# A change to a kernel

A Trainium2 kernel in Tile for eight cores. Each change is traced through the code before it is run; then its result is given, and at the end why.

## The inputs

From the reference program:

~~~python
kernel_name = 'mk_prb_d1_jaxref_r8_12c2d6'
~~~

The reference program's inputs, by name, type and shape, before any split over the cores:

~~~text
L0_attn_hidden_states: bfloat16 [4, 512, 512]
L0_attn_Wq: bfloat16 [4096, 512]
L0_attn_Wk: bfloat16 [1024, 512]
L0_attn_Wv: bfloat16 [1024, 512]
L0_attn_Wo: bfloat16 [512, 4096]
L0_attn_Wg: bfloat16 [4096, 512]
L0_attn_Win: bfloat16 [32, 512]
L0_attn_dt_bias: bfloat16 [32]
L0_attn_A_log_bias: bfloat16 [32]
L0_attn_gnorm_w: bfloat16 [128]
L0_ffn_router_w: bfloat16 [512, 16]
L0_ffn_router_b: bfloat16 [16]
L0_ffn_router_bias: bfloat16 [16]
L0_ffn_ew1: bfloat16 [16, 512, 128]
L0_ffn_eb1: bfloat16 [16, 128]
L0_ffn_ew2: bfloat16 [16, 512, 128]
L0_ffn_eb2: bfloat16 [16, 128]
L0_ffn_ew3: bfloat16 [16, 128, 512]
L0_ffn_eb3: bfloat16 [16, 512]
L0_ffn_sw1: bfloat16 [512, 256]
L0_ffn_sb1: bfloat16 [256]
L0_ffn_sw2: bfloat16 [512, 256]
L0_ffn_sb2: bfloat16 [256]
L0_ffn_sw3: bfloat16 [256, 512]
L0_ffn_sb3: bfloat16 [512]
~~~

## The kernel

This version passes the check below.

~~~python
import ml_dtypes
import numpy as np
import concourse.bass as bass
from concourse import mybir
from concourse.libnrt import PhysicalAddress
from concourse.replica_groups import get_dma_mask_from_physical, logical_to_physical_core_id
BF = mybir.dt.bfloat16
F32 = mybir.dt.float32
ALU = mybir.AluOpType
ACT = mybir.ActivationFunctionType
AX = mybir.AxisListType
GROUP = [list(range(8))]
def input_shard_spec():
    seq = ("core_a", "core_b")
    a = "L0_attn_"
    f = "L0_ffn_"
    return {
        a + "hidden_states": (seq, None, None),
        a + "Wq": ("hbm", None),
        a + "Wk": ("hbm", None),
        a + "Wv": ("hbm", None),
        a + "Wg": ("hbm", None),
        a + "Win": ("hbm", None),
        a + "dt_bias": ("hbm",),
        a + "A_log_bias": ("hbm",),
        a + "Wo": (None, "hbm"),
        f + "ew1": ("hbm", None, None),
        f + "ew2": ("hbm", None, None),
        f + "ew3": ("hbm", None, None),
        f + "eb1": ("hbm", None),
        f + "eb2": ("hbm", None),
        f + "eb3": ("hbm", None),
        f + "sw1": (None, "hbm"),
        f + "sw2": (None, "hbm"),
        f + "sb1": ("hbm",),
        f + "sb2": ("hbm",),
        f + "sw3": ("hbm", None),
    }
def _tables():
    inv = 1.0 / 10000.0 ** (np.arange(0, 128, 2, dtype=np.float32) / 128)
    ang = np.arange(512, dtype=np.float32)[None, :] * inv[:, None]
    cos = np.concatenate([np.cos(ang), np.cos(ang)], 0)
    sin = np.concatenate([np.sin(ang), -np.sin(ang)], 0)
    ident = np.eye(128, dtype=np.float32)
    ones = np.ones((128, 128), np.float32)
    mask = np.where(np.arange(128)[None, :] >= np.arange(128)[:, None], 0.0, -1e30).astype(np.float32)
    hot = np.zeros((128, 16, 16), np.float32)
    for h in range(16):
        hot[:, h, h] = 1.0 / 128
    sel = np.zeros((128, 16, 128), np.float32)
    for h in range(16):
        for r in (h, 32 + h, 64 + h):
            sel[r, h, :] = 1.0
    ca = np.concatenate([ident, ones, mask, hot.reshape(128, -1)], 1)
    cb = np.concatenate([cos, sin], 1)
    return [t.astype(ml_dtypes.bfloat16) for t in (ca, cb, sel.reshape(128, -1))] + [ident]
def kernel(tc, ins, outs):
    nc = tc.nc
    out = outs[0]
    I = {k.replace("L0_attn_", "").replace("L0_ffn_", ""): v for k, v in ins.items()}
    ca_np, cb_np, sel_np, id_np = _tables()
    ca_d = nc.inline_tensor(ca_np, name="ca_tab")
    cb_d = nc.inline_tensor(cb_np, name="cb_tab")
    sel_d = nc.inline_tensor(sel_np, name="sel_tab")
    id_d = nc.inline_tensor(id_np, name="id_tab")
    pid = nc.sync.partition_id()
    half = pid % 2
    NOSYNC = mybir.DependencyInfo(mybir.DependencyClass.NoSync, mybir.DependencyReason.DATA)
    sp_last = [None]
    def sp(ins_):
        if sp_last[0] is not None:
            tc.add_manual_dep(ins_.ins, sp_last[0].ins.name, NOSYNC, reason="sp order")
        sp_last[0] = ins_
        return ins_
    phase = {"ln": [], "silu": [], "ln2": []}
    def act(ph, *a, **k):
        ins_ = nc.scalar.activation(*a, **k)
        if ph == "silu":
            prev = phase["ln"] if not phase["silu"] else phase["silu"][:1]
        elif ph == "ln2":
            prev = phase["silu"] if not phase["ln2"] else phase["ln2"][:1]
        else:
            prev = phase["ln"][:1]
        for p in prev:
            tc.add_manual_dep(ins_.ins, p.ins.name, NOSYNC, reason="act table order")
        phase[ph].append(ins_)
        return ins_
    with (
        tc.tile_pool(name="const", bufs=1) as cp,
        tc.tile_pool(name="ov", bufs=1) as ov,
        tc.tile_pool(name="work", bufs=2) as wp,
        tc.tile_pool(name="psmm", bufs=3, space=bass.MemoryType.PSUM) as pmm,
        tc.tile_pool(name="pssc", bufs=2, space=bass.MemoryType.PSUM) as psc,
        tc.tile_pool(name="psy", bufs=2, space=bass.MemoryType.PSUM) as psy,
        tc.tile_pool(name="pso", bufs=1, space=bass.MemoryType.PSUM) as pso,
    ):
        def mm_tile(dt=F32, shape=(128, 512)):
            return pmm.tile(list(shape), dt, tag="mm", name="mm")
        x = cp.tile([128, 4, 512], BF, name="x")
        xv = I["hidden_states"][0].rearrange("(t p) d -> p t d", p=128)
        nc.scalar.dma_start(out=x[:, 0:2], in_=xv[:, 0:2])
        nc.gpsimd.dma_start(out=x[:, 2:4], in_=xv[:, 2:4])
        eps = cp.tile([128, 1], F32, name="eps")
        nc.vector.memset(eps[:], 1e-5)
        warm = cp.tile([128, 512], BF, name="warm")
        nc.vector.memset(warm[:], 0.0)
        wps = pso.tile([128, 512], F32, tag="o", name="wps")
        for i in range(16):
            nc.tensor.matmul(wps[:], warm[:, 0:128], warm[:], start=True, stop=True)
        ca = cp.tile([128, 640], BF, name="ca")
        nc.scalar.dma_start(out=ca[:], in_=ca_d[:, :])
        ld0 = nc.scalar.preload_act_table_set("natural_log_exp_and_others")
        phase["ln"].append(ld0)
        ident, ones, mask = (ca[:, 128 * i:128 * i + 128] for i in range(3))
        hot = ca[:, 384:640].rearrange("p (h m) -> p h m", h=16)
        WinT = cp.tile([128, 4, 16], BF, name="WinT")
        sp(nc.sync.dma_start_transpose(out=WinT[:], in_=I["Win"][:, :]))
        WkT = ov.tile([128, 4, 512], BF, name="WkT", offset=40960)
        sp(nc.sync.dma_start_transpose(out=WkT[:], in_=I["Wk"][:, :]))
        cb = cp.tile([128, 1024], BF, name="cb")
        nc.gpsimd.dma_start(out=cb[:], in_=cb_d[:, :])
        cosT, sinS = cb[:, 0:512], cb[:, 512:1024]
        idf = cp.tile([128, 128], F32, name="idf")
        nc.gpsimd.dma_start(out=idf[:], in_=id_d[:, :])
        dtb = cp.tile([16, 2], BF, name="dtb")
        nc.gpsimd.dma_start(out=dtb[:, 0:1], in_=I["dt_bias"][:].unsqueeze(1))
        nc.gpsimd.dma_start(out=dtb[:, 1:2], in_=I["A_log_bias"][:].unsqueeze(1))
        sel = cp.tile([128, 2048], BF, name="sel")
        nc.gpsimd.dma_start(out=sel[:], in_=sel_d[:, :])
        sel3 = sel[:].rearrange("p (h j) -> p h j", h=16)
        rw = cp.tile([128, 4, 16], BF, name="rw")
        nc.gpsimd.dma_start(out=rw[:], in_=I["router_w"][:, :].rearrange("(k p) e -> p k e", p=128))
        rb = cp.tile([128, 2, 16], BF, name="rb")
        nc.gpsimd.dma_start(out=rb[:, 0, :], in_=I["router_b"][:].partition_broadcast(128))
        nc.gpsimd.dma_start(out=rb[:, 1, :], in_=I["router_bias"][:].partition_broadcast(128))
        xT = ov.tile([128, 4, 512], BF, name="xT", offset=36864)
        sp(nc.sync.dma_start_transpose(out=xT[:], in_=I["hidden_states"][0]))
        WvT = ov.tile([128, 4, 512], BF, name="WvT", offset=45056)
        sp(nc.sync.dma_start_transpose(out=WvT[:], in_=I["Wv"][:, :]))
        WqT = []
        WgT = []
        WoT = []
        def load_t(lst, name, g, pool, src, **k):
            t = pool.tile([128, 4, 512], BF, name=f"{name}{g}", **k)
            sp(nc.sync.dma_start_transpose(out=t[:], in_=src))
            lst.append(t)
        for g in range(4):
            load_t(WqT, "WqT", g, ov, I["Wq"][g * 512:(g + 1) * 512, :], offset=g * 4096)
        w1 = ov.tile([128, 9, 4, 128], BF, name="w1", offset=61440)
        w2 = ov.tile([128, 9, 4, 128], BF, name="w2", offset=70656)
        w3 = cp.tile([128, 9, 512], BF, name="w3")
        for t, s in ((w1, "sw1"), (w2, "sw2")):
            sp(nc.sync.dma_start(out=t[:, 8], in_=I[s][:, :].rearrange("(k p) i -> p k i", p=128)))
        sp(nc.sync.dma_start(out=w3[:, 8], in_=I["sw3"][:, :]))
        for t, e in ((w1, "ew1"),):
            sp(nc.sync.dma_start(out=t[:, 0:8].rearrange("p e k i -> p (e k) i"),
                                 in_=I[e][:, :, :].rearrange("e (k p) i -> p (e k) i", p=128)))
        for t, e in ((w2, "ew2"),):
            sp(nc.sync.dma_start(out=t[:, 0:8].rearrange("p e k i -> p (e k) i"),
                                 in_=I[e][:, :, :].rearrange("e (k p) i -> p (e k) i", p=128)))
        sp(nc.sync.dma_start(out=w3[:, 0:8], in_=I["ew3"][:, :, :].rearrange("e i d -> i e d")))
        brow = cp.tile([19, 128], BF, name="brow")
        nc.gpsimd.dma_start(out=brow[0:8, :], in_=I["eb1"][:, :])
        nc.gpsimd.dma_start(out=brow[8:9, :], in_=I["sb1"][:].unsqueeze(0))
        nc.gpsimd.dma_start(out=brow[9:17, :], in_=I["eb2"][:, :])
        nc.gpsimd.dma_start(out=brow[17:18, :], in_=I["sb2"][:].unsqueeze(0))
        nc.gpsimd.dma_start(out=brow[18:19, :], in_=I["gnorm_w"][:].unsqueeze(0))
        eb3a = cp.tile([9, 512], BF, name="eb3a")
        nc.gpsimd.dma_start(out=eb3a[0:8, :], in_=I["eb3"][:, :])
        nc.gpsimd.dma_start(out=eb3a[8:9, :], in_=I["sb3"][:].unsqueeze(0))
        G3 = cp.tile([96, 512], BF, name="G3")
        nc.vector.memset(G3[:], 0.0)
        gl = cp.tile([9, 512], BF, name="gl")
        nc.vector.memset(gl[:], 0.5)
        st = cp.tile([128, 4, 6], F32, name="st")
        mv = cp.tile([128, 4, 2], F32, name="mv")
        rs = cp.tile([128, 4], F32, name="rs")
        nm = cp.tile([128, 4], F32, name="nm")
        nmr = cp.tile([128, 4], F32, name="nmr")
        xn = ov.tile([128, 4, 512], BF, name="xn", offset=32768)
        xnT = cp.tile([128, 4, 512], BF, name="xnT")
        for t in range(4):
            nc.vector.bn_stats(out=st[:, t], in_=x[:, t])
            nc.vector.bn_aggr(out=mv[:, t], in_=st[:, t])
            if t % 2 == 1:
                ts = slice(t - 1, t + 1)
                act("ln", rs[:, ts], mv[:, ts, 1], ACT.Ln, bias=eps[:, 0:1])
                act("ln", rs[:, ts], rs[:, ts], ACT.Exp, scale=-0.5)
                nc.vector.tensor_scalar(out=nm[:, ts], in0=mv[:, ts, 0], scalar1=-1.0, scalar2=None, op0=ALU.mult)
                nc.vector.tensor_tensor(out=nmr[:, ts], in0=nm[:, ts], in1=rs[:, ts], op=ALU.mult)
                for tt in (t - 1, t):
                    nc.vector.tensor_scalar(out=xn[:, tt], in0=x[:, tt], scalar1=rs[:, tt:tt + 1], scalar2=nmr[:, tt:tt + 1], op0=ALU.mult, op1=ALU.add)
                for tt in (t - 1, t):
                    tp = mm_tile(BF, (128, 4, 128))
                    for k in range(4):
                        nc.tensor.transpose(tp[:, k], xn[:, tt, k * 128:(k + 1) * 128], ident)
                    nc.vector.tensor_copy(out=xnT[:, :, tt * 128:(tt + 1) * 128], in_=tp[:])
        def proj(ps, lhs, rhs):
            for k in range(4):
                nc.tensor.matmul(ps, lhs(k), rhs(k), start=(k == 0), stop=(k == 3))
        zp = psy.tile([16, 512], F32, tag="y", name="zp")
        proj(zp[:], lambda k: WinT[:, k, :], lambda k: xnT[:, k, :])
        z = ov.tile([16, 512], F32, name="z", offset=49152)
        dtbf = cp.tile([16, 2], F32, name="dtbf")
        nc.vector.tensor_copy(out=dtbf[:], in_=dtb[:])
        nA = cp.tile([16, 1], F32, name="nA")
        act("ln", nA[:], dtbf[:, 1:2], ACT.Exp)
        nc.vector.tensor_scalar(out=z[:], in0=zp[:], scalar1=dtbf[:, 0:1], scalar2=None, op0=ALU.add)
        za = ov.tile([16, 512], F32, name="za", offset=51200)
        nc.vector.scalar_tensor_tensor(out=za[:], in0=z[:], scalar=-1.0, in1=z[:], op0=ALU.mult, op1=ALU.min)
        act("ln", za[:], za[:], ACT.Exp)
        act("ln", za[:], za[:], ACT.Ln, bias=1.0)
        dt = ov.tile([16, 512], F32, name="dt", offset=53248)
        nc.vector.scalar_tensor_tensor(out=dt[:], in0=z[:], scalar=0.0, in1=za[:], op0=ALU.max, op1=ALU.add)
        gg = z
        nc.vector.tensor_scalar(out=gg[:], in0=dt[:], scalar1=nA[:, 0:1], scalar2=-1.0, op0=ALU.mult, op1=ALU.mult)
        rst = ov.tile([16, 4, 128], F32, name="rst", offset=55296)
        nc.vector.memset(rst[:], 1.0)
        nc.vector.memset(rst[:, :, 0:1], 0.0)
        G = ov.tile([16, 512], F32, name="G", offset=57344)
        nc.vector.tensor_tensor_scan(out=G[:], data0=rst[:].rearrange("p a b -> p (a b)"), data1=gg[:], initial=0.0, op0=ALU.mult, op1=ALU.add)
        ld = za
        nc.vector.tensor_scalar(out=ld[:], in0=dt[:], scalar1=1e-30, scalar2=None, op0=ALU.max)
        act("ln", ld[:], ld[:], ACT.Ln)
        nc.vector.tensor_tensor(out=ld[:], in0=ld[:], in1=G[:], op=ALU.subtract)
        ldp = psy.tile([128, 4, 16], F32, tag="y", name="ldp")
        for c in range(4):
            nc.tensor.transpose(ldp[:, c], ld[:, c * 128:(c + 1) * 128], idf[0:16, 0:16])
        nG = cp.tile([128, 4, 16], F32, name="nG")
        nc.vector.tensor_copy(out=nG[:], in_=ldp[:])
        Gr = ov.tile([16, 512], F32, name="Gr", offset=59392)
        nc.vector.tensor_copy(out=G3[0:16, :], in_=G[:])
        nc.vector.tensor_tensor(out=Gr[:], in0=G[:], in1=G3[0:16, :], op=ALU.subtract)
        nc.vector.tensor_copy(out=G3[32:48, :], in_=Gr[:])
        Gm = cp.tile([16, 512], BF, name="Gm")
        nc.vector.tensor_copy(out=Gm[:], in_=Gr[:])
        nc.vector.tensor_tensor(out=Gr[:], in0=Gr[:], in1=Gm[:], op=ALU.subtract)
        nc.vector.tensor_copy(out=G3[64:80, :], in_=Gr[:])
        eg16 = cp.tile([16, 512], BF, name="eg16")
        act("ln", eg16[:], G[:], ACT.Exp)
        egd = nc.dram_tensor("eg_dram", [16, 512], BF)
        sp(nc.sync.dma_start(out=egd[:, :], in_=eg16[:]))
        eG = ov.tile([128, 16, 384], BF, name="eG", offset=32768)
        def rope(ps, dst, adder):
            nc.scalar.activation(dst, ps[:], ACT.Copy)
            t1 = wp.tile([128, 512], BF, name="t1", tag="t1")
            nc.vector.tensor_tensor(out=t1[:], in0=dst, in1=cosT, op=ALU.mult)
            t2 = wp.tile([128, 512], BF, name="t2", tag="t2")
            nc.vector.tensor_tensor(out=t2[0:64], in0=dst[64:128], in1=sinS[64:128], op=ALU.mult)
            nc.vector.tensor_tensor(out=t2[64:128], in0=dst[0:64], in1=sinS[0:64], op=ALU.mult)
            adder.tensor_tensor(out=dst, in0=t1[:], in1=t2[:], op=ALU.add)
        kT = cp.tile([128, 4, 512], BF, name="kT")
        ktok = cp.tile([128, 4, 3, 128], BF, name="ktok")
        vt = cp.tile([128, 4, 512], BF, name="vt")
        for g in range(4):
            ps = mm_tile()
            proj(ps[:], lambda k: WkT[:, k, g * 128:(g + 1) * 128], lambda k: xnT[:, k, :])
            rope(ps, kT[:, g, :], nc.vector)
        for t in range(4):
            ps = mm_tile()
            proj(ps[:], lambda k: xnT[:, k, t * 128:(t + 1) * 128], lambda k: WvT[:, k, :])
            nc.scalar.activation(vt[:, t], ps[:], ACT.Copy)
        lg = psy.tile([128, 4, 16], F32, tag="y", name="lg")
        for t in range(4):
            proj(lg[:, t], lambda k: xT[:, k, t * 128:(t + 1) * 128], lambda k: rw[:, k, :])
        csp = psy.tile([128, 16], F32, tag="y", name="csp")
        proj(csp[:], lambda k: ones, lambda k: rw[:, k, :])
        cs = cp.tile([128, 16], F32, name="cs")
        nc.vector.tensor_copy(out=cs[:], in_=csp[:])
        L = cp.tile([128, 4, 16], F32, name="L")
        rbf = cp.tile([128, 2, 16], F32, name="rbf")
        nc.vector.tensor_copy(out=rbf[:], in_=rb[:])
        for t in range(4):
            nc.vector.scalar_tensor_tensor(out=L[:, t], in0=cs[:], scalar=nm[:, t:t + 1], in1=lg[:, t], op0=ALU.mult, op1=ALU.add)
            nc.vector.scalar_tensor_tensor(out=L[:, t], in0=L[:, t], scalar=rs[:, t:t + 1], in1=rbf[:, 0], op0=ALU.mult, op1=ALU.add)
        r4 = cp.tile([128, 4], F32, name="r4")
        nc.vector.tensor_reduce(out=r4[:], in_=L[:], axis=AX.X, op=ALU.max)
        bc4 = lambda t: t.unsqueeze(2).to_broadcast([128, 4, 16])
        nc.vector.tensor_tensor(out=L[:], in0=L[:], in1=bc4(r4[:]), op=ALU.subtract)
        act("ln", L[:], L[:], ACT.Exp)
        nc.vector.tensor_reduce(out=r4[:], in_=L[:], axis=AX.X, op=ALU.add)
        nc.vector.reciprocal(out=r4[:], in_=r4[:])
        S = cp.tile([128, 4, 16], F32, name="S")
        nc.vector.tensor_tensor(out=S[:], in0=L[:], in1=bc4(r4[:]), op=ALU.mult)
        nc.vector.tensor_tensor(out=S[:], in0=S[:], in1=rbf[:, 1].unsqueeze(1).to_broadcast([128, 4, 16]), op=ALU.add)
        gm = cp.tile([128, 4, 4], F32, name="gm")
        nc.vector.tensor_reduce(out=gm[:], in_=S[:].rearrange("p t (g e) -> p (t g) e", g=4), axis=AX.X, op=ALU.max)
        mx = cp.tile([128, 4, 2], F32, name="mx")
        mn = cp.tile([128, 4, 2], F32, name="mn")
        nc.vector.tensor_tensor(out=mx[:], in0=gm[:, :, 0:2], in1=gm[:, :, 2:4], op=ALU.max)
        nc.vector.tensor_tensor(out=mn[:], in0=gm[:, :, 0:2], in1=gm[:, :, 2:4], op=ALU.min)
        th = cp.tile([128, 4, 2], F32, name="th")
        nc.vector.tensor_tensor(out=th[:, :, 0], in0=mx[:, :, 0], in1=mx[:, :, 1], op=ALU.min)
        nc.vector.tensor_tensor(out=th[:, :, 1], in0=mn[:, :, 0], in1=mn[:, :, 1], op=ALU.max)
        nc.vector.tensor_tensor(out=th[:, :, 0], in0=th[:, :, 0], in1=th[:, :, 1], op=ALU.max)
        kp = cp.tile([128, 4, 4], F32, name="kp")
        nc.vector.tensor_tensor(out=kp[:], in0=gm[:], in1=th[:, :, 0:1].to_broadcast([128, 4, 4]), op=ALU.is_lt)
        nc.vector.tensor_scalar(out=kp[:], in0=kp[:], scalar1=-1e30, scalar2=None, op0=ALU.mult)
        Sm = cp.tile([128, 4, 16], F32, name="Sm")
        nc.vector.tensor_tensor(out=Sm[:].rearrange("p t (g e) -> p (t g) e", g=4), in0=S[:].rearrange("p t (g e) -> p (t g) e", g=4),
                                in1=kp[:].rearrange("p t g -> p (t g)").unsqueeze(2).to_broadcast([128, 16, 4]), op=ALU.add)
        m8 = cp.tile([128, 4, 8], F32, name="m8")
        for t in range(4):
            nc.vector.max(out=m8[:, t], in_=Sm[:, t])
        nc.vector.tensor_tensor(out=Sm[:], in0=Sm[:], in1=m8[:, :, 1:2].to_broadcast([128, 4, 16]), op=ALU.is_ge)
        nc.vector.tensor_tensor(out=S[:], in0=S[:], in1=Sm[:], op=ALU.mult)
        gp = psy.tile([16, 512], F32, tag="y", name="gp")
        for t in range(4):
            nc.tensor.transpose(gp[:, t * 128:(t + 1) * 128], S[:, t], idf[:])
        gT = cp.tile([16, 512], BF, name="gT")
        nc.vector.tensor_copy(out=gT[:], in_=gp[:])
        gd = nc.dram_tensor("gate_dram", [16, 512], BF)
        sp(nc.sync.dma_start(out=gd[:, :], in_=gT[:]))
        sp(nc.sync.dma_start(out=gl[0:8, :], in_=gd[bass.ds(half * 8, 8), :]))
        gb = ov.tile([128, 8, 512], BF, name="gb", offset=45056)
        sp(nc.sync.dma_start(out=gb[:], in_=gd[bass.ds(half * 8, 8), :].partition_broadcast(128)))
        sp(nc.sync.dma_start(out=eG[:], in_=egd[:, 128:512].partition_broadcast(128)))
        for g in range(4):
            load_t(WgT, "WgT", g, ov, I["Wg"][g * 512:(g + 1) * 512, :], offset=16384 + g * 4096)
        for g in range(4):
            load_t(WoT, "WoT", g, cp, I["Wo"][:, g * 512:(g + 1) * 512])
        Pd = cp.tile([128, 4, 16, 128], BF, name="Pd")
        q = cp.tile([128, 16, 512], BF, name="q")
        def q_head(h):
            g = h // 4
            ps = mm_tile()
            proj(ps[:], lambda k: WqT[g][:, k, (h % 4) * 128:(h % 4 + 1) * 128], lambda k: xnT[:, k, :])
            rope(ps, q[:, h, :], nc.gpsimd)
            gbp = psc.tile([128, 512], F32, tag="sc", name="gbp")
            nc.tensor.matmul(gbp[:], sel3[0:96, h, :], G3[:], start=True, stop=False)
            nc.tensor.matmul(gbp[:].rearrange("p (c i) -> p c i", c=4), ident, mask.unsqueeze(1).to_broadcast([128, 4, 128]), start=False, stop=True)
            for c in range(4):
                act("ln", Pd[:, c, h, :], gbp[:, c * 128:(c + 1) * 128], ACT.Exp, bias=nG[:, c, h:h + 1])
        for h in range(4):
            q_head(h)
        bp = psy.tile([128, 19], BF, tag="y", name="bp")
        nc.tensor.transpose(bp[:], brow[:], ident[0:19, 0:19])
        bc = cp.tile([128, 19], F32, name="bc")
        nc.vector.tensor_copy(out=bc[:], in_=bp[:])
        gnc = bc[:, 18:19]
        for h in range(4, 16):
            q_head(h)
            if h % 4 == 0 or h == 15:
                for g in (3 if h == 15 else h // 4 - 1,):
                    tp = mm_tile(BF, (128, 3, 128))
                    for c in range(3):
                        nc.tensor.transpose(tp[:, c], kT[:, g, c * 128:(c + 1) * 128], ident)
                    nc.vector.tensor_copy(out=ktok[:, g], in_=tp[:])
        acc = [psc.tile([128, 512], F32, tag="sc", name="acc"), psc.tile([128, 512], F32, tag="sc", name="acc"),
               psy.tile([128, 512], F32, tag="y", name="acc"), psy.tile([128, 512], F32, tag="y", name="acc")]
        us = {}
        def hidden(e):
            u = wp.tile([128, 512], BF, name="u", tag="u")
            p1 = mm_tile()
            proj(p1[:], lambda k: w1[:, e, k, :], lambda k: xnT[:, k, :])
            s1 = wp.tile([128, 512], BF, name="s1", tag="s1")
            act("silu", s1[:], p1[:], ACT.Silu, bias=bc[:, e:e + 1])
            if e < 8:
                nc.vector.tensor_tensor(out=s1[:], in0=s1[:], in1=gb[:, e], op=ALU.mult)
            p2 = mm_tile()
            proj(p2[:], lambda k: w2[:, e, k, :], lambda k: xnT[:, k, :])
            nc.vector.scalar_tensor_tensor(out=u[:], in0=p2[:], scalar=bc[:, 9 + e:10 + e], in1=s1[:], op0=ALU.add, op1=ALU.mult)
            us[e] = u
        def down(e, last):
            for c in range(4):
                nc.tensor.matmul(acc[c][:], us[e][:, c * 128:(c + 1) * 128], w3[:, e, :], start=(e == 8), stop=last)
        ld1 = nc.scalar.preload_act_table_set("silu_and_others")
        for p in phase["ln"]:
            tc.add_manual_dep(ld1.ins, p.ins.name, NOSYNC, reason="act table order")
        phase["silu"].append(ld1)
        hidden(8)
        prev = 8
        for e in range(8):
            hidden(e)
            down(prev, False)
            prev = e
        for c in range(4):
            nc.tensor.matmul(acc[c][:], gl[:, c * 128:(c + 1) * 128], eb3a[:], start=False, stop=False)
        down(prev, True)
        base = [ov.tile([128, 512], F32, name=f"base{c}", offset=45056 + 2048 * c) for c in range(4)]
        for c in range(4):
            nc.vector.scalar_tensor_tensor(out=base[c][:], in0=x[:, c], scalar=0.5, in1=acc[c][:], op0=ALU.mult, op1=ALU.add)
        sg = ov.tile([128, 16, 512], BF, name="sg", offset=0)
        yg = sg
        St = ov.tile([128, 4, 2, 512], BF, name="St", offset=53248)
        def gate(h):
            ps = mm_tile()
            proj(ps[:], lambda k: WgT[h // 4][:, k, (h % 4) * 128:(h % 4 + 1) * 128], lambda k: xnT[:, k, :])
            act("silu", sg[:, h, :], ps[:], ACT.Silu)
        def attn(g, c):
            cl = slice(c * 128, (c + 1) * 128)
            hs = slice(4 * g, 4 * g + 4)
            sc = psc.tile([128, 4, 128], F32, tag="sc", name="sc")
            nc.tensor.matmul(sc[:], kT[:, g, cl], q[:, hs, cl], start=True, stop=True)
            Pm = wp.tile([128, 4, 128], BF, name="Pm", tag="Pm")
            nc.vector.tensor_tensor(out=Pm[:], in0=sc[:], in1=Pd[:, c, hs, :], op=ALU.mult)
            if c < 3:
                xw = wp.tile([128, 4, 128], BF, name="xw", tag="xw")
                nc.gpsimd.tensor_tensor(out=xw[:], in0=vt[:, c, g * 128:(g + 1) * 128].unsqueeze(1).to_broadcast([128, 4, 128]),
                                        in1=Pd[:, c, hs, 127:128].to_broadcast([128, 4, 128]), op=ALU.mult)
                cps = mm_tile()
                nc.tensor.matmul(cps[:], ktok[:, g, c, :], xw[:].rearrange("p h e -> p (h e)"), start=True, stop=True)
                new, old = St[:, g, c % 2], St[:, g, (c + 1) % 2]
                if c == 0:
                    nc.scalar.activation(new, cps[:], ACT.Copy)
                else:
                    sd = wp.tile([128, 4, 128], BF, name="sd", tag="sd")
                    nc.gpsimd.tensor_tensor(out=sd[:], in0=old.rearrange("p (h e) -> p h e", h=4),
                                            in1=eG[:, hs, c * 128 - 1:c * 128].to_broadcast([128, 4, 128]), op=ALU.mult)
                    nc.vector.tensor_tensor(out=new, in0=cps[:], in1=sd[:].rearrange("p h e -> p (h e)"), op=ALU.add)
            yp = psy.tile([128, 4, 128], F32, tag="y", name="yp")
            nc.tensor.matmul(yp[:], vt[:, c, g * 128:(g + 1) * 128], Pm[:], start=True, stop=(c == 0))
            if c > 0:
                old = St[:, g, (c + 1) % 2]
                qd = wp.tile([128, 4, 128], BF, name="qd", tag="qd")
                nc.vector.tensor_tensor(out=qd[:], in0=q[:, hs, cl], in1=eG[:, hs, c * 128 - 128:c * 128], op=ALU.mult)
                for j in range(4):
                    nc.tensor.matmul(yp[:, j], old[:, j * 128:(j + 1) * 128], qd[:, j, :], start=False, stop=(j == 3))
            nc.scalar.activation(q[:, hs, cl], yp[:], ACT.Square)
            ysb = wp.tile([128, 4, 128], BF, name="ysb", tag="ysb")
            nc.scalar.activation(ysb[:], yp[:], ACT.Copy)
            nc.vector.tensor_tensor(out=sg[:, hs, cl], in0=ysb[:], in1=sg[:, hs, cl], op=ALU.mult)
        every = [ov.tile([128, 8, 512], BF, name=f"every{c}", offset=(16384, 24576, 61440, 69632)[c]) for c in range(4)]
        part = [cp.tile([128, 512], BF, name=f"part{c}") for c in range(4)]
        lnr = cp.tile([16, 512], F32, name="lnr")
        rstd = cp.tile([16, 512], BF, name="rstd")
        def norm(c):
            cl = slice(c * 128, (c + 1) * 128)
            ssp = pso.tile([16, 128], F32, tag="o", name="ssp")
            for h in range(16):
                nc.tensor.matmul(ssp[:], hot[:, h, :], q[:, h, cl], start=(h == 0), stop=(h == 15))
            act("ln2", lnr[:, cl], ssp[:], ACT.Ln, bias=eps[0:16, 0:1])
            act("ln2", rstd[:, cl], lnr[:, cl], ACT.Exp, scale=-0.5)
        def scale(c):
            cl = slice(c * 128, (c + 1) * 128)
            for g in range(4):
                hs = slice(4 * g, 4 * g + 4)
                rbp = mm_tile(F32, (128, 4, 128))
                for j in range(4):
                    nc.tensor.matmul(rbp[:, j], sel3[0:16, 4 * g + j, :], rstd[:, cl], start=True, stop=True)
                nc.vector.scalar_tensor_tensor(out=yg[:, hs, cl], in0=rbp[:], scalar=gnc, in1=sg[:, hs, cl], op0=ALU.mult, op1=ALU.mult)
        def project(c):
            cl = slice(c * 128, (c + 1) * 128)
            op = psc.tile([128, 512], F32, tag="sc", name="op")
            for h in range(16):
                nc.tensor.matmul(op[:], yg[:, h, cl], WoT[h // 4][:, h % 4, :], start=(h == 0), stop=(h == 15))
            nc.vector.tensor_tensor(out=part[c][:], in0=op[:], in1=base[c][:], op=ALU.add)
        def exchange(c):
            cl = slice(c * 128, (c + 1) * 128)
            for arm in tc.SwitchCoreId([mybir.EngineType.Pool], n=128):
                me = arm.logical
                r = me % 8
                phys = [logical_to_physical_core_id(me - r + t) for t in (r, 0)]
                dst = PhysicalAddress.from_phys(phys[1])
                cc.remote_dma(every[c][:, r, :], part[c][:], remote_sem=cc.sems[c], pid=dst.pnc, routing_id=dst.rid,
                              dma_engine_mask=get_dma_mask_from_physical(*phys))
                if r == 0:
                    total = sum(
                        get_dma_mask_from_physical(logical_to_physical_core_id(me + t), phys[0]).bit_count() for t in range(8))
                    cc.wait_inc(cc.sems[c], total, acquire=[every[c][:]])
            ev = every[c][:].rearrange("p (s t) f -> p s t f", t=2)
            nc.vector.tensor_tensor(out=ev[:, :, 0], in0=ev[:, :, 0], in1=ev[:, :, 1], op=ALU.add)
            nc.sync.dma_start(out=out[:, cl, :].rearrange("s p d -> p s d"), in_=ev[:, :, 0])
        for h in range(4):
            gate(h)
        for g in range(3):
            for c in range(4):
                attn(g, c)
                gate(4 * g + 4 + c)
        ld2 = nc.scalar.preload_act_table_set("natural_log_exp_and_others")
        for p in phase["silu"]:
            tc.add_manual_dep(ld2.ins, p.ins.name, NOSYNC, reason="act table order")
        phase["ln2"].append(ld2)
        for c in range(4):
            attn(3, c)
            norm(c)
        for c in range(4):
            nc.gpsimd.memset(every[c][:], 0.0)
        with tc.collective(replica_groups=GROUP, shared_outs=[t[:] for t in every], sems=4) as cc:
            scale(0)
            for c in range(4):
                if c < 3:
                    scale(c + 1)
                project(c)
                exchange(c)
~~~

## The check

Each version is built for the chip and then run in the instruction-level simulator with its race detector on. The run must end, and the outputs must be finite and agree with the reference within bounds. A version can fail by a data race, a semaphore race, a deadlock, NaN or inf, wrong values, a read of memory that it has not written, or a refusal by the build. The simulator fills memory that was never written with NaN and refuses most reads of bytes that still belong to an earlier tile. Tile gives a tile its slot at its first write; tiles of one tag take their slots in the order in which the code first writes them, while other ready work may be reordered; a deadlock over slots is found when the kernel is built.

## Change 1, to the kernel above

~~~diff
--- before.py
+++ after.py
@@ -461,12 +461,15 @@
             ev = every[c][:].rearrange("p (s t) f -> p s t f", t=2)
             nc.vector.tensor_tensor(out=ev[:, :, 0], in0=ev[:, :, 0], in1=ev[:, :, 1], op=ALU.add)
             nc.sync.dma_start(out=out[:, cl, :].rearrange("s p d -> p s d"), in_=ev[:, :, 0])
+        z_d = nc.inline_tensor(np.zeros((1, 4096), ml_dtypes.bfloat16), name="z_tab")
         for h in range(4):
             gate(h)
         for g in range(3):
             for c in range(4):
                 attn(g, c)
                 gate(4 * g + 4 + c)
+        for c in (2, 3, 0, 1):
+            sp(nc.sync.dma_start(out=every[c][:].rearrange("p r f -> p (r f)"), in_=z_d[0, :].partition_broadcast(128)))
         ld2 = nc.scalar.preload_act_table_set("natural_log_exp_and_others")
         for p in phase["silu"]:
             tc.add_manual_dep(ld2.ins, p.ins.name, NOSYNC, reason="act table order")
@@ -474,8 +477,6 @@
         for c in range(4):
             attn(3, c)
             norm(c)
-        for c in range(4):
-            nc.gpsimd.memset(every[c][:], 0.0)
         with tc.collective(replica_groups=GROUP, shared_outs=[t[:] for t in every], sems=4) as cc:
             scale(0)
             for c in range(4):
~~~

### Trace

1. Hunks, in order.
 - A DRAM constant `z_d`, (1, 4096) bf16 zeros, named `z_tab`, is created before the gates.
 - After the `attn`/`gate` loops, four SP DMAs fill `every[2]`, `every[3]`, `every[0]`, `every[1]` from `z_d`, chained through `sp`.
 - The four `nc.gpsimd.memset(every[c][:], 0.0)` after the last `norm` are removed.
 - No PSUM bank, tag or explicit semaphore changes.

2. Is the new operand legal? `z_d[0, :]` has 4096 elements, and `partition_broadcast(128)` gives 128 x 4096, the form used on `I["router_b"][:]`. The destination [128, 8, 512] bf16 becomes [128, 4096] under `"p r f -> p (r f)"`, contiguous at 8192 bytes per partition. Both dtypes are bf16, so no cast is asked of an SP DMA. The repeat is on the source only, while each destination element is named once. Dim 0 of the destination steps partitions. Legal.

3. Is the descriptor count safe? The outer dim of 128 spreads over 16 engines, 8 rows each of 8 KiB. That is nowhere near the 65,535 limit in the Trainium skill's DMA page. `z_d` is inline data like `ca_d`, so its bytes exist before any read.

4. Which earlier tiles hold these bytes?
 - `every[0]` is 16384..24576: `WgT[0]` (16384..20480) and `WgT[1]` (20480..24576).
 - `every[1]` is 24576..32768: `WgT[2]` and `WgT[3]`.
 - `every[2]` is 61440..69632: inside `w1` (61440..70656).
 - `every[3]` is 69632..77824: the end of `w1` and the start of `w2` (70656..79872).
 - `St` is 53248..61440 and `eG` is 32768..45056. `sg` is 0..16384, and `base` ends at 53248. None overlaps an `every` tile.

5. Does a first write now precede a last reader? The write has moved earlier, so the gates are counted. `for h in range(4)` reads `WgT[0]`. In the loop, g=0 calls `gate(4..7)`, g=1 calls `gate(8..11)`, and g=2, c=3 calls `gate(15)`, the last reader of `WgT[3]`. The DMAs stand after that. `attn(3, c)` reads `kT`, `ktok`, `q`, `Pd`, `vt`, `St`, `eG` and `sg`, with no `WgT`. The last readers of `w1` and `w2` are in `hidden(7)`, before `base`. Each slot wait therefore points backwards in the code.

6. Can the SP chain make a cycle? The previous `sp` entry is the load of `WoT[3]`, in `cp`, which depends on no `every` tile. The new order is 2, 3, 0, 1. The DMA for `every[2]` waits for `hidden` matmuls, and the one for `every[1]` for `gate(15)`. No gate or `attn` needs a later SP DMA: `WgT`, `gb` and `eG` are all issued earlier in the chain. The output DMAs need the exchange and follow these fills through their data. No loop closes.

7. Who relied on the removed memsets? On every core, `tensor_tensor(out=ev[:, :, 0], in0=ev[:, :, 0], in1=ev[:, :, 1])` reads all eight slots, yet only r == 0 receives. Cores r = 1..7 need initialised bytes. The DMAs write all 8 x 512 columns of all four tiles, so c=0, c=1, c=2 and c=3 each read zeros there. The vector read is tied to the DMA write by tile dependencies and waits for its completion.

8. Could a zero fill land after a peer's data on core 0? The peer writes `every[c][:, r, :]`; before, a Pool memset was the local writer, now a DMA whose issue is not its completion. The Trainium skill says that only the full semaphore increment shows the data landed, so queue order would not protect this. The line concerned is `tc.collective(replica_groups=GROUP, shared_outs=[t[:] for t in every], sems=4)`. It names all four tiles after their fills in code, so its ready signals depend on the tiles' last writers, and the automatic dependencies cover DMA writers by semaphore. The lowering of those signals is not printed. On the declared interface this closes, though it is the most exposed place.

9. Do transposes meet remote traffic in a new way? All `dma_start_transpose` calls precede the fills in the SP chain, and no transpose is added. The fills are plain copies. `project` on each core still needs `WoT` before `part[c]` is sent. Nothing new arises between transposes on different streams either, since all are on SP.

10. Do the receive counts change? `cc.wait_inc(cc.sems[c], total, ...)` counts remote arrivals only. The fills use scheduler-owned semaphores, not `cc.sems`, so `total` is unaffected. Removing Pool work leaves the `xw` and `sd` operations alone. SBUF totals are unchanged because the offsets are fixed.

11. Weighing: no certain fault appears. The riskiest access is the asynchronous zero fill of core 0's `every[c]` against incoming peer writes, closed by `shared_outs=[t[:] for t in every]` following the fills. The slot reuse is closed by `gate(15)` preceding the fill of `every[1]`. The forecast is a pass with unchanged values.

Verdict before the run: it passes the check (chance of passing: 87 in 100).

### Result

The version passed the check.

## Why change 1 passed

A near version read memory that it had not written, or went out of bounds:

~~~text
concourse.bass_interp.WorkerFailure: Worker process crashed during simulation: 7 (exit code 1), 8 (exit code 1)
Worker 7 raised RuntimeError: Attempt to read data for sbuf tensor every0_980 (id: 142) accessed memory that's potentially conflicting with
- WgT0_445 (line 144, id: 75)
- WgT1_447 (line 144, id: 76)
~~~

From that version to this one:

~~~diff
--- before.py
+++ after.py
@@ -462,4 +462,5 @@
             nc.vector.tensor_tensor(out=ev[:, :, 0], in0=ev[:, :, 0], in1=ev[:, :, 1], op=ALU.add)
             nc.sync.dma_start(out=out[:, cl, :].rearrange("s p d -> p s d"), in_=ev[:, :, 0])
+        z_d = nc.inline_tensor(np.zeros((1, 4096), ml_dtypes.bfloat16), name="z_tab")
         for h in range(4):
             gate(h)
@@ -468,4 +469,6 @@
                 attn(g, c)
                 gate(4 * g + 4 + c)
+        for c in (2, 3, 0, 1):
+            sp(nc.sync.dma_start(out=every[c][:].rearrange("p r f -> p (r f)"), in_=z_d[0, :].partition_broadcast(128)))
         ld2 = nc.scalar.preload_act_table_set("natural_log_exp_and_others")
         for p in phase["silu"]:
~~~

The easiest place to break is the add in `exchange`, `in0=ev[:, :, 0], in1=ev[:, :, 1]`. It reads all eight slots of `every[c]` on every core, although only logical rank 0 is sent anything (`phys[1]`) and only its arm has `acquire=[every[c][:]]`. `every[0]` at offset 16384 lies on `WgT[0]` and `WgT[1]`.

The near version has neither the memsets nor the new DMAs. Worker 7 read `every0_980` and met bytes of `WgT0_445` and `WgT1_447`, exactly that overlap. The added line `sp(nc.sync.dma_start(out=every[c][:].rearrange("p r f -> p (r f)"), in_=z_d[0, :].partition_broadcast(128)))` writes all 4096 elements on 128 partitions of each of the four tiles, so the new tiles own those bytes before the add. `z_d` supplies the source.

The slot reuse is sound: the last `WgT` readers, `gate(12)` to `gate(15)` for `every[1]`, and the `w1`/`w2` readers in `hidden(7)` stand before the fills in the code. On rank 0 the fills also have to precede the peers' pushes. `shared_outs=[t[:] for t in every]` opens after them, and the run reported no race. How its ready signals wait for a DMA is not printed, so that part is likely rather than shown. The rule about foreign bytes comes from the message.

The trace in hindsight. The forecast was right. Step 7 decided it, with the overlaps of step 4 and the last readers of step 5: it saw that receivers exist only at r == 0 while every core reads all slots, and that the DMAs cover them. Step 8 rested on the unprinted lowering of `tc.collective`; the pass settles that the detector found no unordered pair there in the simulator, but settles nothing about the chip. Step 6's claim that no cycle closes is confirmed by the build.

To carry over. When an initialising write of a collective's receive tile is replaced or moved, check that the new write still covers every byte that non-receiving cores read, follows the last reader of the tiles underneath, and stands before the collective that shares the tile.
